# Moving the whole attention max-shift spread onto the Pool engine, with negation and hand-over per quad of heads

A Trainium2 kernel in raw Bass, reviewed for correctness before it was run.

## The reference

~~~python
import numpy as np
import jax
import jax.numpy as jnp
def _softmax(x, axis=-1):
    return jax.nn.softmax(x, axis=axis)
def _gelu(x):
    return jax.nn.gelu(x, approximate=True)
def _silu(x):
    return jax.nn.silu(x)
def _sigmoid(x):
    return jax.nn.sigmoid(x)
def _layernorm(x, axis=-1, eps=1e-05):
    m = jnp.mean(x, axis=axis, keepdims=True)
    v = jnp.var(x, axis=axis, keepdims=True)
    return (x - m) / jnp.sqrt(v + eps)
def _scatter_add(tgt, idx, src, axis=0):
    return tgt.at[idx].add(src)
def _segment_sum(src, seg, n):
    return jax.ops.segment_sum(src, seg, n)
kernel_name = 'mk_pixart_resid_d1_seqx_r8_bc4d80'
def setup_inputs(seed: int=0):
    np.random.seed(seed)
    _w = jnp.asarray
    def _rec_inputs():
        import jax
        import jax.numpy as jnp
        _rk = jax.random.key(seed)
        x = 7.22e-05 + 1 * jax.random.normal(jax.random.fold_in(_rk, 1), (16, 128, 128), jnp.float32)
        _lenS = 128 - jax.random.randint(jax.random.fold_in(_rk, 7), (16,), 0, max(1, 128 // 4) + 1, jnp.int32)
        _lenS2 = 128 - jax.random.randint(jax.random.fold_in(_rk, 8), (16,), 0, max(1, 128 // 4) + 1, jnp.int32)
        _ctx_1024P = jax.random.normal(jax.random.fold_in(_rk, 11), (16, 16, 128), jnp.float32)
        _ctx_1024c = jax.random.dirichlet(jax.random.fold_in(_rk, 511), 0.3 * jnp.ones((16,), jnp.float32), (16, 128))
        _ctx_1024t = jnp.einsum('bsk,bkd->bsd', _ctx_1024c, _ctx_1024P)
        _ctx_1024t = _ctx_1024t * jax.lax.rsqrt(jnp.mean(jnp.square(_ctx_1024t)) + 1e-12) * 0.953939
        ctx_1024 = 5.54337e-07 + 0.0180436 * (_ctx_1024t + 0.3 * jax.random.normal(jax.random.fold_in(_rk, 611), (16, 128, 128), jnp.float32))
        cond_1024 = 0.000192168 + 0.0182672 * jax.random.normal(jax.random.fold_in(_rk, 12), (16, 128), jnp.float32)
        return (x, ctx_1024, cond_1024)
    x, ctx_1024, cond_1024 = _rec_inputs()
    def _L0_xcond_setup():
        import jax, jax.numpy as jnp
        import numpy as np
        B, S, H, L = (4, 256, 128, 4)
        CLAMP_LO, CLAMP_HI = (1e-08, 1.0 - 1e-08)
        LN_EPS = 1e-05
        def _linear_scan(a, b):
            def combine(left, right):
                al, bl = left
                ar, br = right
                return (ar * al, ar * bl + br)
            _, h = jax.lax.associative_scan(combine, (a, b), axis=1)
            return h
        def _mingru(x, Wz, bz, Wh, bh):
            z = jax.nn.sigmoid(jnp.einsum('bsi,hi->bsh', x, Wz) + bz)
            h_tilde = jnp.tanh(jnp.einsum('bsi,hi->bsh', x, Wh) + bh)
            a = jnp.clip(1.0 - z, CLAMP_LO, CLAMP_HI)
            return _linear_scan(a, z * h_tilde)
        def _layernorm(x, gamma, beta):
            mu = jnp.mean(x, axis=-1, keepdims=True)
            var = jnp.mean(jnp.square(x - mu), axis=-1, keepdims=True)
            return (x - mu) * jax.lax.rsqrt(var + LN_EPS) * gamma + beta
        def _stack(x, Wz, bz, Wh, bh, gamma, beta):
            h = x
            for i in range(L):
                h_new = _mingru(h, Wz[i], bz[i], Wh[i], bh[i])
                if i > 0:
                    h_new = h_new + h
                h = _layernorm(h_new, gamma, beta)
            return h
        key = jax.random.key(seed)
        ks = jax.random.split(key, 13)
        s = 1.0 / np.sqrt(H)
        u = lambda k, shape: jax.random.uniform(k, shape, jnp.float32, -s, s)
        return {'x': jax.random.normal(ks[0], (B, S, H), jnp.float32), 'fwd_Wz': u(ks[1], (L, H, H)), 'fwd_bz': u(ks[2], (L, H)), 'fwd_Wh': u(ks[3], (L, H, H)), 'fwd_bh': u(ks[4], (L, H)), 'bwd_Wz': u(ks[5], (L, H, H)), 'bwd_bz': u(ks[6], (L, H)), 'bwd_Wh': u(ks[7], (L, H, H)), 'bwd_bh': u(ks[8], (L, H)), 'fusion_W': u(ks[9], (H, 2 * H)), 'fusion_b': u(ks[10], (H,)), 'ln_gamma': jnp.ones((H,), jnp.float32), 'ln_beta': jnp.zeros((H,), jnp.float32)}
    _L0_xcond_all = _L0_xcond_setup()
    _L0_xcond_in = {k: v for k, v in _L0_xcond_all.items() if k in ('fusion_W', 'fusion_b', 'ln_gamma', 'ln_beta')}
    del _L0_xcond_all
    def _L0_ffn_setup():
        import jax, jax.numpy as jnp
        import numpy as np
        D_MODEL = 128
        N_HEAD = 16
        HEAD_DIM = D_MODEL // N_HEAD
        D_FF = 512
        N_EXPERTS = 4
        EPS = 1e-05
        def _layer_norm(x, gamma, beta):
            mu = jnp.mean(x, axis=-1, keepdims=True)
            var = jnp.mean((x - mu) ** 2, axis=-1, keepdims=True)
            return (x - mu) / jnp.sqrt(var + EPS) * gamma + beta
        key = jax.random.key(seed)
        ks = jax.random.split(key, 20)
        f32 = jnp.float32
        sc = 1.0 / np.sqrt(D_MODEL)
        scf = 1.0 / np.sqrt(D_FF)
        return {'src': jax.random.normal(ks[0], (4, 64, D_MODEL), f32), 'Wq': jax.random.normal(ks[1], (D_MODEL, D_MODEL), f32) * sc, 'bq': jnp.zeros((D_MODEL,), f32), 'Wk': jax.random.normal(ks[2], (D_MODEL, D_MODEL), f32) * sc, 'bk': jnp.zeros((D_MODEL,), f32), 'Wv': jax.random.normal(ks[3], (D_MODEL, D_MODEL), f32) * sc, 'bv': jnp.zeros((D_MODEL,), f32), 'Wo': jax.random.normal(ks[4], (D_MODEL, D_MODEL), f32) * sc, 'bo': jnp.zeros((D_MODEL,), f32), 'router_w': jax.random.normal(ks[5], (D_MODEL, 1), f32) * 0.05, 'router_b': jnp.zeros((1,), f32), 'W1': jax.random.normal(ks[6], (N_EXPERTS, D_MODEL, D_FF), f32) * sc, 'b1': jnp.zeros((N_EXPERTS, D_FF), f32), 'W2': jax.random.normal(ks[7], (N_EXPERTS, D_FF, D_MODEL), f32) * scf, 'b2': jnp.zeros((N_EXPERTS, D_MODEL), f32), 'ln1_g': jnp.ones((D_MODEL,), f32), 'ln1_b': jnp.zeros((D_MODEL,), f32), 'ln2_g': jnp.ones((D_MODEL,), f32), 'ln2_b': jnp.zeros((D_MODEL,), f32)}
    _L0_ffn_all = _L0_ffn_setup()
    _L0_ffn_in = {k: v for k, v in _L0_ffn_all.items() if k in ('Wq', 'bq', 'Wk', 'bk', 'Wv', 'bv', 'Wo', 'bo', 'router_w', 'router_b', 'W1', 'b1', 'W2', 'b2', 'ln1_g', 'ln1_b', 'ln2_g', 'ln2_b')}
    del _L0_ffn_all
    return {'x': x, 'ctx_1024': ctx_1024, 'cond_1024': cond_1024, 'L0_xcond_fusion_W': _L0_xcond_in['fusion_W'], 'L0_xcond_fusion_b': _L0_xcond_in['fusion_b'], 'L0_xcond_ln_gamma': _L0_xcond_in['ln_gamma'], 'L0_xcond_ln_beta': _L0_xcond_in['ln_beta'], 'L0_ffn_Wq': _L0_ffn_in['Wq'], 'L0_ffn_bq': _L0_ffn_in['bq'], 'L0_ffn_Wk': _L0_ffn_in['Wk'], 'L0_ffn_bk': _L0_ffn_in['bk'], 'L0_ffn_Wv': _L0_ffn_in['Wv'], 'L0_ffn_bv': _L0_ffn_in['bv'], 'L0_ffn_Wo': _L0_ffn_in['Wo'], 'L0_ffn_bo': _L0_ffn_in['bo'], 'L0_ffn_router_w': _L0_ffn_in['router_w'], 'L0_ffn_router_b': _L0_ffn_in['router_b'], 'L0_ffn_W1': _L0_ffn_in['W1'], 'L0_ffn_b1': _L0_ffn_in['b1'], 'L0_ffn_W2': _L0_ffn_in['W2'], 'L0_ffn_b2': _L0_ffn_in['b2'], 'L0_ffn_ln1_g': _L0_ffn_in['ln1_g'], 'L0_ffn_ln1_b': _L0_ffn_in['ln1_b'], 'L0_ffn_ln2_g': _L0_ffn_in['ln2_g'], 'L0_ffn_ln2_b': _L0_ffn_in['ln2_b']}
def reference(x, ctx_1024, cond_1024, L0_xcond_fusion_W, L0_xcond_fusion_b, L0_xcond_ln_gamma, L0_xcond_ln_beta, L0_ffn_Wq, L0_ffn_bq, L0_ffn_Wk, L0_ffn_bk, L0_ffn_Wv, L0_ffn_bv, L0_ffn_Wo, L0_ffn_bo, L0_ffn_router_w, L0_ffn_router_b, L0_ffn_W1, L0_ffn_b1, L0_ffn_W2, L0_ffn_b2, L0_ffn_ln1_g, L0_ffn_ln1_b, L0_ffn_ln2_g, L0_ffn_ln2_b):
    import jax
    import jax.numpy as jnp
    def _L0_xcond_ref(x, fwd_Wz, fwd_bz, fwd_Wh, fwd_bh, bwd_Wz, bwd_bz, bwd_Wh, bwd_bh, fusion_W, fusion_b, ln_gamma, ln_beta):
        import jax, jax.numpy as jnp
        import numpy as np
        B, S, H, L = (4, 256, 128, 4)
        CLAMP_LO, CLAMP_HI = (1e-08, 1.0 - 1e-08)
        LN_EPS = 1e-05
        def _linear_scan(a, b):
            def combine(left, right):
                al, bl = left
                ar, br = right
                return (ar * al, ar * bl + br)
            _, h = jax.lax.associative_scan(combine, (a, b), axis=1)
            return h
        def _mingru(x, Wz, bz, Wh, bh):
            z = jax.nn.sigmoid(jnp.einsum('bsi,hi->bsh', x, Wz) + bz)
            h_tilde = jnp.tanh(jnp.einsum('bsi,hi->bsh', x, Wh) + bh)
            a = jnp.clip(1.0 - z, CLAMP_LO, CLAMP_HI)
            return _linear_scan(a, z * h_tilde)
        def _layernorm(x, gamma, beta):
            mu = jnp.mean(x, axis=-1, keepdims=True)
            var = jnp.mean(jnp.square(x - mu), axis=-1, keepdims=True)
            return (x - mu) * jax.lax.rsqrt(var + LN_EPS) * gamma + beta
        def _stack(x, Wz, bz, Wh, bh, gamma, beta):
            h = x
            for i in range(L):
                h_new = _mingru(h, Wz[i], bz[i], Wh[i], bh[i])
                if i > 0:
                    h_new = h_new + h
                h = _layernorm(h_new, gamma, beta)
            return h
        h_fwd = _stack(x, fwd_Wz, fwd_bz, fwd_Wh, fwd_bh, ln_gamma, ln_beta)
        h_bwd = _stack(jnp.flip(x, axis=1), bwd_Wz, bwd_bz, bwd_Wh, bwd_bh, ln_gamma, ln_beta)
        h_bwd = jnp.flip(h_bwd, axis=1)
        h_comb = jnp.concatenate([h_fwd, h_bwd], axis=-1)
        return jnp.einsum('bsi,hi->bsh', h_comb, fusion_W) + fusion_b
    def _L0_ffn_ref(src, Wq, bq, Wk, bk, Wv, bv, Wo, bo, router_w, router_b, W1, b1, W2, b2, ln1_g, ln1_b, ln2_g, ln2_b):
        import jax, jax.numpy as jnp
        import numpy as np
        D_MODEL = 128
        N_HEAD = 16
        HEAD_DIM = D_MODEL // N_HEAD
        D_FF = 512
        N_EXPERTS = 4
        EPS = 1e-05
        def _layer_norm(x, gamma, beta):
            mu = jnp.mean(x, axis=-1, keepdims=True)
            var = jnp.mean((x - mu) ** 2, axis=-1, keepdims=True)
            return (x - mu) / jnp.sqrt(var + EPS) * gamma + beta
        B, T, _ = src.shape
        q = (src @ Wq + bq).reshape(B, T, N_HEAD, HEAD_DIM)
        k = (src @ Wk + bk).reshape(B, T, N_HEAD, HEAD_DIM)
        v = (src @ Wv + bv).reshape(B, T, N_HEAD, HEAD_DIM)
        scale = HEAD_DIM ** (-0.5)
        scores = jnp.einsum('bqhd,bkhd->bhqk', q, k) * scale
        probs = jax.nn.softmax(scores, axis=-1)
        attn = jnp.einsum('bhqk,bkhd->bqhd', probs, v).reshape(B, T, D_MODEL)
        attn = attn @ Wo + bo
        x = _layer_norm(src + attn, ln1_g, ln1_b)
        keys = (x @ router_w + router_b)[..., 0]
        expert_idx = jnp.remainder(jnp.floor(keys).astype(jnp.int32), N_EXPERTS)
        ff_out = jnp.zeros_like(x)
        for e in range(N_EXPERTS):
            h = jax.nn.relu(x @ W1[e] + b1[e])
            y = h @ W2[e] + b2[e]
            ff_out = ff_out + jnp.where((expert_idx == e)[..., None], y, 0.0)
        return _layer_norm(x + ff_out, ln2_g, ln2_b)
    x = x + _L0_xcond_ref(_layernorm(x, axis=-1), ctx_1024, cond_1024, ctx_1024, cond_1024, ctx_1024, cond_1024, ctx_1024, cond_1024, L0_xcond_fusion_W, L0_xcond_fusion_b, L0_xcond_ln_gamma, L0_xcond_ln_beta)
    x = x + _L0_ffn_ref(_layernorm(x, axis=-1), L0_ffn_Wq, L0_ffn_bq, L0_ffn_Wk, L0_ffn_bk, L0_ffn_Wv, L0_ffn_bv, L0_ffn_Wo, L0_ffn_bo, L0_ffn_router_w, L0_ffn_router_b, L0_ffn_W1, L0_ffn_b1, L0_ffn_W2, L0_ffn_b2, L0_ffn_ln1_g, L0_ffn_ln1_b, L0_ffn_ln2_g, L0_ffn_ln2_b)
    return x
_drawn_inputs = setup_inputs
def setup_inputs(seed=0):
    import zlib
    import numpy as np
    out = dict(_drawn_inputs(seed))
    spreads = {'L0_xcond_ln_gamma': (1.0, 0.2),
     'L0_xcond_ln_beta': (0.0, 0.1),
     'L0_ffn_bq': (0.0, 0.1),
     'L0_ffn_bk': (0.0, 0.8),
     'L0_ffn_bv': (0.0, 0.1),
     'L0_ffn_bo': (0.0, 0.1),
     'L0_ffn_b1': (0.0, 0.331),
     'L0_ffn_b2': (0.0, 0.1),
     'L0_ffn_ln1_g': (1.0, 0.2),
     'L0_ffn_ln1_b': (0.0, 0.1),
     'L0_ffn_ln2_g': (1.0, 0.2),
     'L0_ffn_ln2_b': (0.0, 0.1)}
    factors = {}
    for name, (base, spread) in spreads.items():
        noise = np.random.default_rng([zlib.crc32(name.encode()), seed]).standard_normal(out[name].shape)
        drawn = base * np.exp(spread * noise) if base else spread * noise
        out[name] = jnp.asarray(drawn.astype(out[name].dtype))
    for name, factor in factors.items():
        out[name] = (out[name] * factor).astype(out[name].dtype)
    return out
~~~

## The kernel before

This version passed the check below.

Parts that the change does not touch are left out, as marked.

~~~python
from contextlib import ExitStack
import concourse.bass as bass
from concourse import mybir
F32 = mybir.dt.float32
BF16 = mybir.dt.bfloat16
F32R = mybir.dt.float32r
I32 = mybir.dt.int32
U32 = mybir.dt.uint32
ALU = mybir.AluOpType
ACT = mybir.ActivationFunctionType
AX = mybir.AxisListType
P = 128
CHUNK = 512
TPC = CHUNK // P
LAYERS = 4
NHEAD = 16
HD = P // NHEAD
NE = 4
DFF = 512
FC = DFF // P
EPS = 1e-5
CLAMP_LO, CLAMP_HI = 1e-8, 1.0 - 1e-8
RSQRT_MAGIC = float(0x5F1FFF77)
RSQRT_STEPS = ((0.7038757896311395, 1.6818510386049268), (0.50000015752812, 1.5000004725843))
VPITCH = 2048 + 128
R_COND, R_GAMMA, R_BETA, R_FB, R_BQ, R_BK, R_G1, R_B1LN, R_B1 = 0, 4, 5, 6, 7, 8, 9, 10, 11
NVEC = R_B1 + NE * FC
STEPS = 8
QUADS_ACT, QUADS_DVE = ((0, 2), (2, 0), (3, 1)), ((1, 3),)
SHIFTS_POOL = (2, 3)
PAIRS = STEPS // 2
def build(nc, x, ctx_w, cond, fusion_w, fusion_b, ln_gamma, ln_beta, wq, bq, wk, bk, wv, bv, wo, bo,
          router_w, router_b, w1, b1, w2, b2, ln1_g, ln1_b, ln2_g, ln2_b, out):
    B, S, D = x.shape
    NT = B
    NG = NT // TPC
    assert (S, D) == (P, P) and NT % TPC == 0
    SCALE = float(HD) ** -0.5
    with ExitStack() as stack:
        def sb(name, shape, dt=F32):
            return stack.enter_context(nc.sbuf_tensor(name, shape, dt))
        def sem(name):
            return stack.enter_context(nc.semaphore(name))
        bank = [stack.enter_context(nc.psum_tensor(f"bank{i}", [P, 512], F32)) for i in range(8)]
        x_rows = sb("x_rows", [P, NT, P])
        ident = sb("ident", [P, P])
        rw_s = sb("rw_s", [P, 1])
        ident_bf = sb("ident_bf", [P, P], BF16)
        head_mask = sb("head_mask", [P, NHEAD])
        quad_mask = sb("quad_mask", [P, 4])
        sel_k = sb("sel_k", [P, 4, 6, 32], F32R)
        sel_q = sb("sel_q", [P, 4, 5, 32], F32R)
        ctx_rows = sb("ctx_rows", [P, LAYERS, P])
        gate_wT = sb("gate_wT", [P, LAYERS, P + 1])
        gate_cur = sb("gate_cur", [P, P + 1])
        fw_rows = sb("fw_rows", [P, 2, P])
        fwT = sb("fwT", [P, 2, P])
        vec_rows = sb("vec_rows", [NVEC, P])
        vec = sb("vec", [P, NVEC])
        wq_s, wk_s, wv_s, wo_s = (sb(n, [P, P]) for n in ("wq_s", "wk_s", "wv_s", "wo_s"))
        w1_hi, w1_lo = (sb(n, [P, NE, DFF], F32R) for n in ("w1_hi", "w1_lo"))
        w2_s = sb("w2_s", [P, NE, FC, P])
        rb_bc = sb("rb_bc", [P, 1])
# ... lines 64 to 69 left out
        with nc.sbuf_tensor("work", [P, NHEAD, CHUNK], F32) as work:
            pass
        q_m = sb("q_m", [P, NHEAD, CHUNK], F32R)
        b_buf, s_buf = work[:, 0:4, :], work[:, 4:8, :]
        n_buf = work[:, 8:12, :].rearrange("p k (t c) -> p k t c", c=P)
# ... lines 75 to 83 left out
        q_hi, q_lo, k_hi, k_lo = (sb(n, [P, CHUNK], F32R) for n in ("q_hi", "q_lo", "k_hi", "k_lo"))
        k_st = sb("k_st", [P, NHEAD // 4, CHUNK], F32R)
        v_z = sb("v_z", [P, TPC, VPITCH])
        def v_blocks(off):
            return v_z[:, :, off:off + 8 * 136].rearrange("p t (h y) -> p t h y", y=136)[:, :, :, 0:HD]
        v_dims = (v_blocks(0), v_blocks(1024 + 64))
        def ones_in_v(t):
            return v_blocks(64)[:, t], v_blocks(1024)[:, t]
        mx = sb("mx", [P, 2, NHEAD])
        mneg = sb("mneg", [P, 2, NHEAD], BF16)
        ones_bf = sb("ones_bf", [P, P], BF16)
        probs = sb("probs", [P, 2, NHEAD, P])
        diag = [h[d][:, 0:CHUNK].bitcast(BF16).rearrange("p (i q) -> p i q", q=P) for d in range(2)]
        def diag_of(j):
            return diag[j // 2][:, 4 * (j % 2):4 * (j % 2) + 4, :]
        w1_in = probs[:, 0, :, :].rearrange("p (e a) q -> p e (a q)", e=NE)
# ... lines 100 to 119 left out
        ks_p ks_act ks_dve qs_p qm_act qm_dve xnb_r
        sc_p mx_r mneg_r diag_r st_p exp_r pv_p sums_r att_r wo_p r1_r xh1_r xh1T_p xaT_s xa_hi_r xa_lo_r key_p mask_r
        maskT_p maskT_s b2_p hid_p relu_r y_p ym_r acc0_r acc_r xh2_r fin_pool o_r dve2""".split()
        s = {n: sem(n) for n in names}
# ... lines 124 to 128 left out
        def chunk_of(k):
            c = (k % STEPS) // 2
            return slice(c * CHUNK, (c + 1) * CHUNK)
        class Chain:
            def __init__(self, eng, sm, base=0):
                self.eng, self.sm, self.base, self.n = eng, sm, base, 0
            def mark(self, ins):
                ins.then_inc(self.sm, 1)
                self.n += 1
            def then(self, ins):
                self.mark(ins)
                self.eng.wait_ge(self.sm, self.base + self.n)
        def wait(eng, name, value):
            if not isinstance(value, int) or value > 0:
                eng.wait_ge(s[name], value)
        def token_stats(dve, ch, src, slot, first=0, between=None):
            for i in range(TPC):
                last = dve.bn_stats(st[:, slot, first + i, :], src(i))
# ... lines 147 to 150 left out
        class Coefficients:
            LINKS = 12
            def __init__(self, dve, ch, slot, n, at=0):
                self.dve, self.ch, self.i = dve, ch, at
                self.before = ch.n
                self.mean_var = [st[:, slot, 0:n, j] for j in (1, 2, 4, 5)]
# ... lines 157 to 168 left out
            def link(self, i):
# ... lines 170 to 175 left out
                    dve.tensor_tensor(mdif, even_m, odd_m, ALU.subtract)
                    return dve.scalar_tensor_tensor(out=m2, in0=even_v, scalar=P * EPS, in1=odd_v,
                                                    op0=ALU.add, op1=ALU.add)
                if i == 1:
                    return dve.scalar_tensor_tensor(out=w, in0=mdif, scalar=0.25, in1=mdif,
                                                    op0=ALU.mult, op1=ALU.mult)
                if i == 2:
                    return dve.scalar_tensor_tensor(out=v, in0=m2, scalar=1.0 / P, in1=w,
                                                    op0=ALU.mult, op1=ALU.add)
                if i == 3:
                    return dve.tensor_scalar(w.bitcast(U32), v.bitcast(U32), 1, None, ALU.logical_shift_right)
                if i == 4:
                    return dve.tensor_scalar(y.bitcast(I32), w.bitcast(I32), -1.0, RSQRT_MAGIC,
                                             ALU.mult, ALU.add)
                if i < 11:
                    step, j = divmod(i - 5, 3)
                    half, one_and_half = RSQRT_STEPS[step]
                    if j == 0:
                        return dve.scalar_tensor_tensor(out=w, in0=y, scalar=-half, in1=y,
                                                        op0=ALU.mult, op1=ALU.mult)
                    if j == 1:
                        return dve.tensor_tensor(w, w, v, ALU.mult)
                    return dve.scalar_tensor_tensor(out=self.rstd if step else y, in0=w, scalar=one_and_half,
                                                    in1=y, op0=ALU.add, op1=ALU.mult)
                return dve.scalar_tensor_tensor(out=self.nmr, in0=msum, scalar=-0.5, in1=self.rstd,
                                                op0=ALU.mult, op1=ALU.mult)
        def normalise(dve, dst, src, slot, first=0, between=None):
            for i in range(TPC):
                last = dve.tensor_scalar(dst(i), src(i), co[:, slot, 0, first + i:first + i + 1],
                                         co[:, slot, 1, first + i:first + i + 1], ALU.mult, ALU.add)
                if between and i < TPC - 1:
                    between()
            return last
        def spread_shift(eng, g, t):
            if not isinstance(g, int) or g or t:
                eng.wait_ge(s["st_p"], NHEAD * g + 4 * t)
            for j in range(4):
                eng.tensor_tensor(diag_of(j), ident_bf[:, :].unsqueeze(1).to_broadcast([P, 4, P]),
                                  mneg[:, t % 2, 4 * j:4 * j + 4].unsqueeze(2).to_broadcast([P, 4, P]),
                                  ALU.mult).then_inc(s["diag_r"], 1)
        def u_bank(k, layer0):
            return bank[(k // 2) % 2 if layer0 else k % 2]
        def rows_bank(k):
            return bank[2 + k % 4]
        def cols_bank(k):
            return bank[6 + k % 2]
        block = stack.enter_context(nc.Block())
        @block.sync
        def _(sp):
            xr = x.rearrange("b s d -> s b d")
            r = 0
            for v in (cond[0:LAYERS, :], ln_gamma, ln_beta, fusion_b, bq, bk, ln1_g, ln1_b,
                      b1.rearrange("e (c d) -> (e c) d", d=P)):
                v2 = v if len(v.shape) == 2 else v.rearrange("(o d) -> o d", o=1)
                if r == 0:
                    sp.dma_start(x_rows[:, 0:TPC, :], xr[:, 0:TPC, :]).then_inc(x_in[0], 16)
                    sp.dma_start(ctx_rows[:, :, :], ctx_w[0:LAYERS].rearrange("l h i -> h l i")).then_inc(s["ctx_in"], 16)
                sp.dma_start(vec_rows[r:r + v2.shape[0], :], v2).then_inc(s["vec_in"], 16)
                r += v2.shape[0]
            for c in range(1, NG):
                sp.dma_start(x_rows[:, TPC * c:TPC * (c + 1), :], xr[:, TPC * c:TPC * (c + 1), :]).then_inc(x_in[c], 16)
            sp.dma_start(fw_rows[:, :, :], fusion_w.rearrange("h (a i) -> h a i", a=2)).then_inc(s["fw_in"], 16)
            for t, w in ((wq_s, wq), (wk_s, wk), (wv_s, wv), (wo_s, wo)):
                sp.dma_start(t[:, :], w).then_inc(s["attw_in"], 16)
            for t, v in ((bv_bc, bv), (bo_bc, bo), (g2_bc, ln2_g), (b2ln_bc, ln2_b), (rb_bc, router_b)):
                sp.dma_start(t[:, :], v.rearrange("(o d) -> o d", o=1).to_broadcast([P, v.shape[0]])).then_inc(s["bc_in"], 16)
            sp.dma_start(rw_s[:, :], router_w).then_inc(s["rw_in"], 16)
            sp.wait_ge(s["pool_init"], 1)
            for t in range(TPC):
                sp.dma_start(b2_blk[NE * t:NE * t + NE, t, :], b2).then_inc(s["b2_in"], 16)
            sp.dma_start(w1_in, w1.rearrange("e d f -> d e f")).then_inc(s["w1_in"], 16)
            for e in range(NE):
                sp.dma_start(w2_s[:, e, :, :], w2[e].rearrange("(c f) d -> f c d", f=P)).then_inc(s["w2_in"], 16)
# ... lines 249 to 254 left out
        def _(pool):
            pool.memset(ident[:, :], 0.0).then_inc(s["ident_done"], 1)
            pool.memset(ident_bf[:, :], 0.0).then_inc(s["ident_done"], 1)
            pool.wait_ge(s["ident_done"], 2)
            for m in (ident[:, :], ident_bf[:, :]):
                pool.affine_select(out=m, in_=m, compare_op=ALU.not_equal, fill=1.0, base=0,
                                   pattern=[[-1, P]], channel_multiplier=1).then_inc(s["ident_done"], 1)
# ... lines 262 to 268 left out
            def decay(l, k, dirs=1):
# ... lines 270 to 272 left out
                pool.tensor_tensor(b_buf[:, i, :], z_buf[:, i, :], t_buf[:, i, :],
                                   ALU.mult).then_inc(s["decay"], dirs)
                for d in ((k % 2,) if dirs == 1 else (0, 1)):
                    keep = slice(1, P) if d == 0 else slice(0, P - 1)
                    pool.tensor_scalar(a_buf[d][:, (k // 2) % 2, :, keep], tiles(z_buf[:, i, :])[:, :, keep],
                                       -1.0, 1.0, ALU.mult, ALU.add).then_inc(s["decay"], 1)
            for k in range(0, STEPS, 2):
                decay(0, k, dirs=2)
# ... lines 281 to 290 left out
            for e in range(NE):
                pool.tensor_scalar(w1_hi[:, e, :], w1_in[:, e, :], 1.0, 1.0, ALU.mult, ALU.mult).then_inc(s["w1_split"], 1)
            for e in range(NE):
                pool.wait_ge(s["w1_split"], NE + e)
                pool.tensor_tensor(w1_lo[:, e, :], w1_in[:, e, :], w1_hi[:, e, :].bitcast(F32),
                                   ALU.subtract).then_inc(s["w1_split"], 1)
            pool.wait_ge(s["bc_in"], 16 * 5)
            def residual(g):
                pool.wait_ge(s["xn_r"], g + 1)
                wait(pool, "r1_r", g)
                pool.tensor_tensor(xnb[:, :, :], xn[:, :, :], bo_bc[:, :].unsqueeze(1).to_broadcast([P, TPC, P]),
                                   ALU.add).then_inc(s["xnb_r"], 1)
            def add_expert(g, e):
                pool.wait_ge(s["ym_r"], NE * g + e + 1)
                if e == 1:
                    pool.wait_ge(s["acc0_r"], g + 1)
                else:
                    pool.wait_ge(s["acc_r"], (NE - 1) * g + e - 1)
                pool.tensor_tensor(acc[:, :, :], acc[:, :, :], ym[:, e % 2, :, :],
                                   ALU.add).then_inc(s["acc_r"], 1)
            def finish(g, last=False):
                pool.wait_ge(s["x1_r"], g + 1)
                pool.tensor_tensor(x1b[:, :, :], x_rows[:, bass.ds(g * TPC, TPC), :],
                                   b2ln_bc[:, :].unsqueeze(1).to_broadcast([P, TPC, P]),
                                   ALU.add).then_inc(s["fin_pool"], 1)
                if last:
                    return
                pool.wait_ge(s["xh2_r"], g + 1)
                wait(pool, "out_done", 16 * g)
                pool.tensor_tensor(o_s[:, :, :], xh2[:, :, :], g2_bc[:, :].unsqueeze(1).to_broadcast([P, TPC, P]),
                                   ALU.mult).then_inc(s["fin_pool"], 1)
                pool.wait_ge(s["fin_pool"], 2 * g + 2)
                pool.tensor_tensor(o_s[:, :, :], o_s[:, :, :], x1b[:, :, :], ALU.add).then_inc(s["o_r"], 1)
            def group(g, moe=True):
                def shift(t):
                    if t in SHIFTS_POOL:
                        pool.wait_ge(s["mneg_r"], TPC * g + t + 1)
                        spread_shift(pool, g, t)
                shift(1)
                residual(g)
                shift(2)
                if moe:
                    add_expert(g - 1, 1)
                shift(3)
                if moe:
                    add_expert(g - 1, 2)
                    add_expert(g - 1, 3)
                    finish(g - 1)
            group(0, moe=False)
            with pool.Fori(1, NG - 1) as g:
                group(g)
            group(NG - 1)
            for e in range(1, NE - 1):
                add_expert(NG - 1, e)
            finish(NG - 1, last=True)
        @block.tensor
        def _(pe):
            def turn(dst, src, n=P):
                return pe.transpose(dst, src, ident[0:n, 0:n])
            pe.wait_ge(s["ident_done"], 4)
            pe.wait_ge(s["ctx_in"], 16)
            for l in range(LAYERS):
                last = turn(bank[0][:, l * P:(l + 1) * P], ctx_rows[:, l, :])
            last.then_inc(s["prep_T"], 1)
            pe.wait_ge(s["vec_in"], 16 * 9)
            turn(bank[1][:, 0:NVEC], vec_rows[:, :], NVEC).then_inc(s["prep_T"], 1)
            def turn_x(c):
                pe.wait_ge(s["x_norm"], c + 1)
                for t in range(TPC):
                    last = turn(rows_bank(c)[:, t * P:(t + 1) * P], n_buf[:, c, t, :])
                last.then_inc(s["x_rowsT"], 1)
            def gate_in(l, k, layer0=False):
                n = l * STEPS + k
                if layer0:
                    wait(pe, "gated", n - 2)
                    pe.wait_ge(s["x_cols"], k // 2 + 1)
                    pe.matmul(u_bank(k, True)[:, :], gate_wT[:, 0, 0:P], xT[:, chunk_of(k)],
                              start=True, stop=True).then_inc(s["u_ready"], 2)
                    return
                if k == 0:
                    pe.wait_ge(s["w_cur"], l)
                wait(pe, "gated", n - 1)
                wait(pe, "h_ready", n - STEPS + 1)
                pe.matmul(u_bank(k, False)[:, :], gate_cur[:, 0:P], h[k % 2][:, chunk_of(k)],
                          start=True, stop=True).then_inc(s["u_ready"], 1)
            def to_rows(l, k):
                n, m = l * STEPS + k, l * (STEPS // 2) + k // 2
                if isinstance(l, int) and l == 0 and k < 4:
                    pe.wait_ge(s["x_cols"], k + 1)
                wait(pe, "s_ready", n + 1)
                wait(pe, "n_dve" if k % 2 == 0 else "n_act", m - 1)
                src = h[k % 2][:, chunk_of(k)]
                for t in range(TPC):
# ... lines 384 to 389 left out
            def to_cols(l, k):
                n, m = l * STEPS + k, l * (STEPS // 2) + k // 2
                wait(pe, "n_dve" if k % 2 == 0 else "n_act", m + 1)
                wait(pe, "h_ready", n - 1)
                for t in range(TPC):
# ... lines 395 to 399 left out
            def window(l, j, first=0, last=PAIRS, gates=True, layer0=False):
                if first <= j - 2 < last:
                    to_rows(l, 2 * j - 3)
                if gates:
                    gate_in(l, 2 * j, layer0)
                    if not layer0:
                        gate_in(l, 2 * j + 1)
                if first <= j - 3 < last:
# ... lines 408 to 443 left out
            def stack_keys(g):
                pe.wait_ge(s["k_lo_r"], g + 1)
                if isinstance(g, int) and g == 0:
                    pe.wait_ge(s["q_lo_r"], 1)
                wait(pe, "mx_r", NHEAD * g)
                wait(pe, "exp_r", NHEAD * g)
                for j in range(4):
                    for at, src in ((2, k_hi), (0, k_lo)):
                        w = sel_k[:, j, at:at + 4, :].rearrange("p b c -> p (b c)")
                        last = pe.matmul(bank[j][:, :], w, src[:, :], start=(at > 0), stop=(at == 0))
                    last.then_inc(s["ks_p"], 1)
            def stack_queries(g):
# ... lines 456 to 458 left out
                for j, b in enumerate((2, 3, 0, 1)):
                    for at, src in ((1, q_hi), (0, q_lo)):
                        w = sel_q[:, j, at:at + 4, :].rearrange("p b c -> p (b c)")
                        last = pe.matmul(bank[b][:, :], w, src[:, :], start=(at > 0), stop=(at == 0))
                    last.then_inc(s["qs_p"], 1)
            def values(g, dst=bank[7]):
# ... lines 465 to 469 left out
            def score_for_max(g, t, j):
                if t == 0 and j == 0:
                    pe.wait_ge(s["qm_act"], len(QUADS_ACT) * (g + 1))
                    pe.wait_ge(s["qm_dve"], len(QUADS_DVE) * (g + 1))
                wait(pe, "mx_r", NHEAD * g + 4 * t + j - 1)
                for i in range(4):
                    last = pe.matmul(bank[j % 2][:, i * P:(i + 1) * P], q_m[:, 4 * j + i, t * P:(t + 1) * P],
                                     k_st[:, j, t * P:(t + 1) * P], start=True, stop=True)
                last.then_inc(s["sc_p"], 1)
            def shifted_scores(g, t):
                for j in range(4):
                    wait(pe, "exp_r", NHEAD * g + 4 * t + j - 1)
                    dst = bank[2 + j % 2]
                    k_t, q_t = k_st[:, j, t * P:(t + 1) * P], q_m[:, 4 * j:4 * j + 4, t * P:(t + 1) * P]
                    pe.matmul(dst[:, :], k_t, q_t, start=True, stop=False, skip_group_check=True)
                    pe.wait_ge(s["diag_r"], NHEAD * g + 4 * t + j + 1)
                    last = pe.matmul(dst[:, :], ones_bf[:, :], diag_of(j), start=False, stop=True, skip_group_check=True)
                    last.then_inc(s["st_p"], 1)
                    if t < TPC - 1:
                        score_for_max(g, t + 1, j)
            def weighted_values(g, t, moe):
                pe.wait_ge(s["exp_r"], NHEAD * g + 4 * t + 4)
                if t == 0:
                    pe.wait_ge(s["v_r"], g + 1)
                    if moe:
                        pe.wait_ge(s["acc0_r"], g)
                else:
                    pe.wait_ge(s["att_r"], TPC * g + t)
                for half in range(2):
# ... lines 499 to 533 left out
            def hidden(g, e, behind=(), flip=0, pieces=range(FC)):
                for c in pieces:
# ... lines 536 to 542 left out
                    if e == 0 and c == 0:
                        pe.wait_ge(s["xa_lo_r"], g + 1)
                    pe.matmul(dst[:, :], w1_hi[:, e, at], xa_lo[:, :], start=False, stop=True).then_inc(s["hid_p"], 1)
            def expert_out(g, e, t):
                if t == 0:
# ... lines 548 to 555 left out
            def expert(g, e):
                for t in range(TPC):
                    expert_out(g, e, t)
            def group(g, moe=True, more=True):
                m = g - 1
                shifted_scores(g, 0)
# ... lines 562 to 660 left out
        def _(act):
# ... lines 662 to 743 left out
            def exps(g, t):
                wait(act, "pv_p", TPC * g + t - 1)
                for j in range(4):
                    act.wait_ge(s["st_p"], NHEAD * g + 4 * t + j + 1)
                    act.activation(probs[:, t % 2, 4 * j:4 * j + 4, :], tiles(bank[2 + j % 2][:, :]), ACT.Exp,
                                   scale=SCALE).then_inc(s["exp_r"], 1)
# ... lines 750 to 763 left out
            def mask_rows(g):
                act.wait_ge(s["maskT_p"], g + 1)
                act.activation(maskT[:, :], bank[5][0:TPC * NE, 0:P], ACT.Identity).then_inc(s["maskT_s"], 1)
            def group(g, moe=True, more=True):
                m = g - 1
                exps(g, 0)
# ... lines 770 to 822 left out
        def _(dve):
# ... lines 824 to 842 left out
            for blocks, n, value in ((sel_k[:, :, 0:2, :], 2, 0.0), (sel_k[:, :, 4:6, :], 2, 0.0), (sel_k[:, :, 2:4, :], 2, 1.0),
                                     (sel_q[:, :, 0::2, :], 3, 0.0), (sel_q[:, :, 1::2, :], 2, 1.0)):
                eye = ident[:, :].rearrange("p (j c) -> p j c", c=32).unsqueeze(2).to_broadcast([P, 4, n, 32])
                last = dve.tensor_scalar(blocks, eye, value, None, ALU.mult)
            last.then_inc(s["mask_done"], 1)
            dve.wait_ge(s["pool_init"], 5)
            def clip(ch, l, k, layer0=False):
                n, d = l * STEPS + k, k % 2
                a = a_buf[d][:, (k // 2) % 2, :, slice(1, P) if d == 0 else slice(0, P - 1)]
                wait(dve, "decay", 2 * (n + (2 if layer0 and d == 0 else 1)))
                ch.mark(dve.tensor_scalar(a, a, CLAMP_LO, CLAMP_HI, ALU.max, ALU.min))
                return ch.n
            def scan(ch, l, k, clipped, layer0=False):
                n, d, i = l * STEPS + k, k % 2, ((k - k % 2) if layer0 else k) % 4
                dve.wait_ge(ch.sm, ch.base + clipped)
                wait(dve, "rows_ready", n - 3)
                a = a_buf[d][:, (k // 2) % 2, :, :].rearrange("p t c -> p (t c)")
                b, out_s = b_buf[:, i, :], s_buf[:, k % 4, :]
                if d:
                    a, b, out_s = a[:, ::-1], b[:, ::-1], out_s[:, ::-1]
                dve.tensor_tensor_scan(out_s, a, b, 0.0, ALU.mult, ALU.add).then_inc(s["s_ready"], 1)
            def stats(ch, l, k, between):
                wait(dve, "rows_ready", l * STEPS + k + 1)
                token_stats(dve, ch, lambda i: rows_bank(k)[:, i * P:(i + 1) * P], (k // 2) % 2, TPC * (k % 2),
                            between)
            def norm(l, k, between):
                wait(dve, "coef", l * PAIRS + k // 2 + 1)
                if isinstance(l, int) and l == 0:
                    dve.wait_ge(s["x_rowsT"], NG)
                wait(dve, "cols_ready", l * STEPS + k - 3)
                normalise(dve, lambda i: n_buf[:, k % 4, i, :], lambda i: rows_bank(k)[:, i * P:(i + 1) * P],
                          (k // 2) % 2, between=between).then_inc(s["n_dve"], 1)
            SPLIT = 7
            def window(ch, l, j, first=0, last=PAIRS, scans=True, layer0=False, side=None):
                old = new = None
                if first <= j - 2 < last:
                    wait(dve, "n_act", l * PAIRS + j - 3)
                    old = Coefficients(dve, ch, j % 2, 2 * TPC, at=SPLIT)
                def old_link():
                    if old and old.i < old.LINKS:
# ... lines 883 to 910 left out
            for j in range(PAIRS):
                links = x_stats((3,)) if j == 0 else None
                window(ch, 0, j, layer0=True, side=links)
                if j == 0:
                    x_norm((3,), links)
            PER_LAYER = 2 * STEPS + PAIRS * (Coefficients.LINKS - 1)
# ... lines 917 to 922 left out
            class Norm:
                LINKS = Coefficients.LINKS
# ... lines 925 to 944 left out
                wait(dve, "xnb_r", g)
                norm.finish(ch, lambda i: xn[:, i, :], "xn_r")
            ch = Chain(dve, s["dve1"], before + (LAYERS - 1) * PER_LAYER)
            window(ch, LAYERS - 1, PAIRS, scans=False)
            front = front_rows(ch, 0, fused=bank[1])
            window(ch, LAYERS - 1, PAIRS + 1, scans=False, side=front)
            finish_front(ch, 0, front)
            def low_parts(g, q_bank=bank[6], k_bank=bank[7]):
                for lo, hi, src, bias, ready, done in ((k_lo, k_hi, k_bank, R_BK, "k_hi_r", "k_lo_r"),
                                                       (q_lo, q_hi, q_bank, R_BQ, "q_hi_r", "q_lo_r")):
                    dve.wait_ge(s[ready], g + 1)
                    dve.scalar_tensor_tensor(out=lo[:, :], in0=src[:, :], scalar=col(bias), in1=hi[:, :].bitcast(F32),
                                             op0=ALU.add, op1=ALU.subtract).then_inc(s[done], 1)
            def key_stacks(g):
                for j in (1, 3):
                    dve.wait_ge(s["ks_p"], 4 * g + j + 1)
                    dve.tensor_copy(k_st[:, j, :], bank[j][:, :]).then_inc(s["ks_dve"], 1)
            def query_heads(g):
                for j, b in QUADS_DVE:
                    dve.wait_ge(s["qs_p"], 4 * g + j + 1)
                    for i in range(4):
                        last = dve.tensor_scalar(q_m[:, 4 * j + i, :], bank[b][:, :], quad_mask[:, i:i + 1], None,
                                                 ALU.mult)
                    last.then_inc(s["qm_dve"], 1)
            def value_rows(g, src_bank=bank[7]):
                dve.wait_ge(s["v_p"], g + 1)
                for half, dst in enumerate(v_dims):
                    at = slice(64 * half, 64 * half + 64)
                    src = tiles(src_bank[:, :])[:, :, at].rearrange("p t (h y) -> p t h y", y=HD)
                    bias = bv_bc[:, at].rearrange("p (h y) -> p h y", y=HD).unsqueeze(1).to_broadcast([P, TPC, 8, HD])
                    last = dve.tensor_tensor(dst, src, bias, ALU.add)
                last.then_inc(s["v_r"], 1)
            def maxima(g, t, between=no_link):
                for j in range(4):
                    dve.wait_ge(s["sc_p"], NHEAD * g + 4 * t + j + 1)
                    dve.reduce_max(mx[:, t % 2, 4 * j:4 * j + 4], tiles(bank[j % 2][:, :]),
                                   AX.X).then_inc(s["mx_r"], 1)
                    between()
                dve.wait_ge(s["mx_r"], NHEAD * g + 4 * t + 4)
                wait(dve, "diag_r", NHEAD * g + 4 * t - 4)
                dve.tensor_scalar(mneg[:, t % 2, :], mx[:, t % 2, :], -1.0, None, ALU.mult).then_inc(s["mneg_r"], 1)
                if t not in SHIFTS_POOL:
                    dve.wait_ge(s["mneg_r"], TPC * g + t + 1)
                    spread_shift(dve, g, t)
            def attended(ch, g, t, between=no_link):
                dve.wait_ge(s["sums_r"], TPC * g + t + 1)
                if t == 0:
                    wait(dve, "wo_p", g)
                ch.mark(dve.reciprocal(sums[:, :], sums[:, :]))
                between()
                dve.wait_ge(ch.sm, ch.base + ch.n)
                at = slice(t * P, (t + 1) * P)
                dve.tensor_tensor(att[0:64, at], bank[4][0:64, 0:P], sums[64:128, :], ALU.mult)
                dve.tensor_tensor(att[64:128, at], bank[4][64:128, P:2 * P], sums[0:64, :],
                                  ALU.mult).then_inc(s["att_r"], 1)
            def first_norm(ch, g):
                dve.wait_ge(s["wo_p"], g + 1)
                dve.wait_ge(s["xnb_r"], g + 1)
                dve.tensor_tensor(r1[:, :, :], tiles(bank[4][:, :]), xnb[:, :, :], ALU.add).then_inc(s["r1_r"], 1)
                dve.wait_ge(s["r1_r"], g + 1)
                return Norm(ch, lambda i: r1[:, i, :])
            def floor(ch, dst, src, flag):
                ch.then(dve.tensor_copy(ki[:, :], src))
                ch.then(dve.tensor_copy(dst, ki[:, :]))
                ch.then(dve.tensor_tensor(flag, dst, src, ALU.is_gt))
                ch.then(dve.tensor_tensor(dst, dst, flag, ALU.subtract))
            def xa_low(g):
                dve.wait_ge(s["xa_hi_r"], g + 1)
                dve.tensor_tensor(xa_lo[:, :], xaT[:, :], xa_hi[:, :].bitcast(F32), ALU.subtract).then_inc(s["xa_lo_r"], 1)
            def route(ch, g):
                dve.wait_ge(s["key_p"], g + 1)
                ch.then(dve.tensor_scalar(key[:, :], bank[5][:, 0:TPC], rb_bc[:, :], None, ALU.add))
                fl, quarter, fq, flag = (kf[:, i, :] for i in range(4))
                floor(ch, fl, key[:, :], flag)
                ch.then(dve.tensor_scalar(quarter, fl, 1.0 / NE, None, ALU.mult))
                floor(ch, fq, quarter, flag)
                ch.then(dve.scalar_tensor_tensor(out=fl, in0=fq, scalar=-float(NE), in1=fl, op0=ALU.mult, op1=ALU.add))
                wait(dve, "maskT_p", g)
                for e in range(NE):
                    last = dve.tensor_scalar(mask[:, :, e], fl, float(e), None, ALU.is_equal)
                last.then_inc(s["mask_r"], 1)
            def masked(g, e):
# ... lines 1027 to 1029 left out
                dve.tensor_tensor(ym[:, e % 2, :, :], tiles(bank[5][:, :]),
                                  mask[:, :, e:e + 1].to_broadcast([P, TPC, P]), ALU.mult).then_inc(s["ym_r"], 1)
            def first_expert(g):
                masked(g, 0)
# ... lines 1034 to 1039 left out
            def finish_second(ch, g, norm):
                wait(dve, "o_r", g)
                dve.wait_ge(s["xh1T_p"], min(g + 2, NG) if isinstance(g, int) else g + 2)
                norm.finish(ch, lambda i: xh2[:, i, :], "xh2_r")
            def group(ch, g, moe=True, more=True):
                m = g - 1
                maxima(g, 1)
                if moe:
                    first_expert(m)
                maxima(g, 2)
                norm = front_rows(ch, g + 1) if more else None
                link = norm.link if more else no_link
                attended(ch, g, 0, between=link)
                link()
# ... lines 1054 to 1078 left out
                route(ch, g)
                norm = second_norm(ch, m) if moe else None
                if more:
                    maxima(g + 1, 0, between=norm.link if moe else no_link)
                if moe:
                    finish_second(ch, m, norm)
# ... lines 1085 to 1093 left out
            value_rows(0)
            group(ch, 0, moe=False)
            before, PER_GROUP = ch.n, 3 * (Norm.LINKS + 1) + 1 + TPC + 11
            with dve.Fori(1, NG - 1) as g:
                ch = Chain(dve, s["dve2"], (g - 1) * PER_GROUP + before)
                group(ch, g)
                assert ch.n == PER_GROUP, ch.n
            ch = Chain(dve, s["dve2"], before + (NG - 2) * PER_GROUP)
            group(ch, NG - 1, more=False)
            first_expert(NG - 1)
            for e in range(1, NE):
# ... lines 1105 to 1110 left out
            dve.wait_ge(s["out_done"], 16 * (NG - 1))
            ch.then(dve.tensor_tensor(o_s[:, :, :], xh2[:, :, :], g2_bc[:, :].unsqueeze(1).to_broadcast([P, TPC, P]),
                                      ALU.mult))
            dve.wait_ge(s["fin_pool"], 2 * NG - 1)
            dve.tensor_tensor(o_s[:, :, :], o_s[:, :, :], x1b[:, :, :], ALU.add).then_inc(s["o_r"], 1)
_P = "L0_ffn_"
_INS = ["x", "ctx_1024", "cond_1024", "L0_xcond_fusion_W", "L0_xcond_fusion_b", "L0_xcond_ln_gamma",
# ... lines 1118 to 1120 left out
def kernel(**inputs):
# ... lines 1122 to 1127 left out
    for name in _INS:
        a = _np.ascontiguousarray(inputs[name])
        arrays[f"in_{name}_dram"] = a
        args.append(nc.dram_tensor(f"in_{name}_dram", a.shape, _mybir.dt.from_np(a.dtype), kind="ExternalInput").ap())
    shape = _np.shape(inputs["x"])
    args.append(nc.dram_tensor("out_dram", shape, _mybir.dt.float32, kind="ExternalOutput").ap())
# ... lines 1134 to 1137 left out
~~~

## The change

The softmax shift is applied by a matmul of ones against diagonal blocks built from the negated row maxima. Until now DVE built those blocks for token tiles 0 and 1 and Pool for tiles 2 and 3, and the maxima of all sixteen heads were negated in one instruction. This version gives every block to Pool and has DVE negate each quad of four heads by itself, for quads 0 to 2 right behind the next quad's reduction. Pool can then build one quad while DVE reduces a later one, and each diagonal block is reused as soon as its own matmul has read it.

~~~diff
--- before.py
+++ after.py
@@ -26,9 +26,8 @@
 R_COND, R_GAMMA, R_BETA, R_FB, R_BQ, R_BK, R_G1, R_B1LN, R_B1 = 0, 4, 5, 6, 7, 8, 9, 10, 11
 NVEC = R_B1 + NE * FC
 STEPS = 8
 QUADS_ACT, QUADS_DVE = ((0, 2), (2, 0), (3, 1)), ((1, 3),)
-SHIFTS_POOL = (2, 3)
 PAIRS = STEPS // 2
 def build(nc, x, ctx_w, cond, fusion_w, fusion_b, ln_gamma, ln_beta, wq, bq, wk, bk, wv, bv, wo, bo,
           router_w, router_b, w1, b1, w2, b2, ln1_g, ln1_b, ln2_g, ln2_b, out):
     B, S, D = x.shape
@@ -205,15 +204,8 @@
                                          co[:, slot, 1, first + i:first + i + 1], ALU.mult, ALU.add)
                 if between and i < TPC - 1:
                     between()
             return last
-        def spread_shift(eng, g, t):
-            if not isinstance(g, int) or g or t:
-                eng.wait_ge(s["st_p"], NHEAD * g + 4 * t)
-            for j in range(4):
-                eng.tensor_tensor(diag_of(j), ident_bf[:, :].unsqueeze(1).to_broadcast([P, 4, P]),
-                                  mneg[:, t % 2, 4 * j:4 * j + 4].unsqueeze(2).to_broadcast([P, 4, P]),
-                                  ALU.mult).then_inc(s["diag_r"], 1)
         def u_bank(k, layer0):
             return bank[(k // 2) % 2 if layer0 else k % 2]
         def rows_bank(k):
             return bank[2 + k % 4]
@@ -320,27 +312,34 @@
                 pool.tensor_tensor(o_s[:, :, :], xh2[:, :, :], g2_bc[:, :].unsqueeze(1).to_broadcast([P, TPC, P]),
                                    ALU.mult).then_inc(s["fin_pool"], 1)
                 pool.wait_ge(s["fin_pool"], 2 * g + 2)
                 pool.tensor_tensor(o_s[:, :, :], o_s[:, :, :], x1b[:, :, :], ALU.add).then_inc(s["o_r"], 1)
-            def group(g, moe=True):
-                def shift(t):
-                    if t in SHIFTS_POOL:
-                        pool.wait_ge(s["mneg_r"], TPC * g + t + 1)
-                        spread_shift(pool, g, t)
-                shift(1)
+            def spread_shift(g, t):
+                for j in range(4):
+                    pool.wait_ge(s["mneg_r"], NHEAD * g + 4 * t + j + 1)
+                    wait(pool, "st_p", NHEAD * g + 4 * t + j - 3)
+                    pool.tensor_tensor(diag_of(j), ident_bf[:, :].unsqueeze(1).to_broadcast([P, 4, P]),
+                                       mneg[:, t % 2, 4 * j:4 * j + 4].unsqueeze(2).to_broadcast([P, 4, P]),
+                                       ALU.mult).then_inc(s["diag_r"], 1)
+            def group(g, moe=True, more=True):
+                spread_shift(g, 1)
                 residual(g)
-                shift(2)
+                spread_shift(g, 2)
                 if moe:
                     add_expert(g - 1, 1)
-                shift(3)
+                spread_shift(g, 3)
                 if moe:
                     add_expert(g - 1, 2)
                     add_expert(g - 1, 3)
+                if more:
+                    spread_shift(g + 1, 0)
+                if moe:
                     finish(g - 1)
+            spread_shift(0, 0)
             group(0, moe=False)
             with pool.Fori(1, NG - 1) as g:
                 group(g)
-            group(NG - 1)
+            group(NG - 1, more=False)
             for e in range(1, NE - 1):
                 add_expert(NG - 1, e)
             finish(NG - 1, last=True)
         @block.tensor
@@ -974,19 +973,22 @@
                     bias = bv_bc[:, at].rearrange("p (h y) -> p h y", y=HD).unsqueeze(1).to_broadcast([P, TPC, 8, HD])
                     last = dve.tensor_tensor(dst, src, bias, ALU.add)
                 last.then_inc(s["v_r"], 1)
             def maxima(g, t, between=no_link):
+                def negate(j):
+                    at = slice(4 * j, 4 * j + 4)
+                    dve.wait_ge(s["mx_r"], NHEAD * g + 4 * t + j + 1)
+                    dve.tensor_scalar(mneg[:, t % 2, at], mx[:, t % 2, at], -1.0, None, ALU.mult).then_inc(s["mneg_r"], 1)
                 for j in range(4):
                     dve.wait_ge(s["sc_p"], NHEAD * g + 4 * t + j + 1)
                     dve.reduce_max(mx[:, t % 2, 4 * j:4 * j + 4], tiles(bank[j % 2][:, :]),
                                    AX.X).then_inc(s["mx_r"], 1)
                     between()
-                dve.wait_ge(s["mx_r"], NHEAD * g + 4 * t + 4)
-                wait(dve, "diag_r", NHEAD * g + 4 * t - 4)
-                dve.tensor_scalar(mneg[:, t % 2, :], mx[:, t % 2, :], -1.0, None, ALU.mult).then_inc(s["mneg_r"], 1)
-                if t not in SHIFTS_POOL:
-                    dve.wait_ge(s["mneg_r"], TPC * g + t + 1)
-                    spread_shift(dve, g, t)
+                    if j == 0:
+                        wait(dve, "diag_r", NHEAD * g + 4 * t - 4)
+                    else:
+                        negate(j - 1)
+                negate(3)
             def attended(ch, g, t, between=no_link):
                 dve.wait_ge(s["sums_r"], TPC * g + t + 1)
                 if t == 0:
                     wait(dve, "wo_p", g)
~~~

## The check

The check is the build for the chip, then a run in the instruction-level simulator with its race detector on. The run must end, and the outputs must be finite and agree with the reference within bounds. The ways it can end:

A. it passes
B. a data race: two accesses to the same memory (SBUF, PSUM or DRAM) that nothing orders, a PSUM bank conflict among them
C. a semaphore race: a wait that different increments can meet, or an increment or clear that is not ordered with a wait and can change what the wait sees
D. deadlock or hang: instructions wait on each other for ever, whether the build finds the cycle, the simulator stops, or the run times out
E. NaN or inf turns up in an output or on the way
F. wrong values: finite, but they differ from the reference by more than the check allows
G. a read of memory that was never written or still holds another tile's data, or an access out of bounds
H. the build refuses the kernel: no space, an operand or instruction that the hardware rules do not allow, or a check of the builder such as low-precision accumulation
I. the chip stops the program with an error

## The review, before the run

Index the work by n = 16g + 4t + j, for group g, token tile t and head quad j.

**mneg_r counts.** `negate(j)` now increments once per quad, so sixteen times per group. Pool waits for `NHEAD * g + 4 * t + j + 1`, which is n+1. In `maxima`, the trips j = 1, 2, 3 run `negate(0..2)` and `negate(3)` follows the loop, so there are four per call. DVE is the only engine that increments it. Safe.

**diag blocks, reuse.** `diag_of(j)` was last read by the matmul with index n−4, whose completion brings `st_p` to n−3. Pool waits for `NHEAD * g + 4 * t + j - 3`, exactly that. For g = t = 0 the value is at most 0 and `wait` skips it. The four blocks are disjoint 1 KiB ranges per partition, so Pool may write one while PE reads another.

**diag blocks, first write.** They lie over `h`. `spread_shift(0, 0)` waits on `mneg_r`, which follows `sc_p`. PE issues that after its last use of the first `CHUNK` columns of `h`, where the blocks lie. The same chain orders the reads of `ident_bf` behind `ident_done`.

**diag_r.** PE waits for n+1. Pool is now the only incrementer, in the order (0,0), (0,1), … (3,3). The trips check out with NG = 4. There is one call before `group(0)`, then tiles 1–3 of each group. The `g + 1` call runs for groups 0, 1 and 2, and `more=False` stops it in group 3. That makes 64 increments, none missing or repeated.

**mneg slots.** Slot t%2 was last read by Pool for tile t−2, which ends at diag_r = 16g+4t−4. DVE waits for that value at j = 0, before its first `negate`. For (g+1, 0) it is 16g+12, the end of `spread_shift(g, 2)`. Safe.

**mx.** `negate(j)` waits for `mx_r` n+1, so the read after write on DVE is covered. The overwrite two tiles later waits for `sc_p`. Within a group PE reaches that score only after the diagonal matmul of the tile before, which needed that tile's negation. Across groups the `exp_r` wait in `stack_keys` gives the same order.

**PSUM.** `score_for_max` still waits for the reduction two quads back on `bank[j % 2]`. `shifted_scores` still waits for `exp_r`. Neither relied on DVE having finished all four maxima before the first diagonal block.

**Deadlock, the place that deserves the least trust.** Pool is in order, and `residual(g)` now stands behind `spread_shift(g, 1)`. That shift needs only `maxima(g, 1)`, first in DVE's group, and PE's `shifted_scores(g, 0)`, first in PE's group. The later users of `xnb_r`, `first_norm(g)` and the finish of front g+1, come after `maxima(g, 1)` on DVE.

`spread_shift(g + 1, 0)` stands before `finish(g - 1)`. DVE runs `maxima(g + 1, 0)` before `finish_second(m)`, so the two orders agree. Of Pool, `finish_second(m)` asks only for `o_r` of the previous finish, which Pool issued a group earlier.

`finish(g - 2)` now gates `spread_shift(g, 1)`. It needs `xh2_r` from DVE's group g−1. The `xh1T_p` value needed there precedes the `key_p` that `route(g - 1)` has already awaited. No cycle appears. The order of `add_expert` against tiles 2 and 3 is unchanged.

**Lost ordering.** DVE no longer waits on `st_p`. The `sc_p` waits imply the same PE progress, because each score matmul follows the corresponding shifted matmul in PE order.

**Numerics, shapes, build.** The bf16 product with the identity is the same operation that Pool already ran for tiles 2 and 3. Negation by quads gives the same values. `maxima` marks nothing on the DVE chain, so `PER_GROUP` stands. The wait expressions have forms already used in these loops.

What remains is the omitted code: a leftover use of `mneg_r` at its old scale, or a hidden DVE wait that contradicts Pool's order.

Chances: A 87%, B 4%, C 1%, D 5%, E 0.5%, F 1%, G 0.5%, H 1%, I 0%.
Forecast: A.

## The result

The version passed the check.

## Which parts matter

Each of these was run through the same check:

- the change without its part at lines 209 to 215 (from `def spread_shift(eng, g, t):`) of the kernel before: passed the check

## Why

The check passed. The reasons below are read from the printed code. No run took away a wait, so none shows which waits are needed.

**Diagonal blocks.** Write n = 16g + 4t + j. Pool writes `diag_of(j)`, and PE reads it in the second matmul of `shifted_scores`. The previous reader of a block is the matmul with index n−4, and its completion brings `st_p` to n−3. Pool waits for `NHEAD * g + 4 * t + j - 3`, which is that value. In the first tile it is at most 0, and `wait` skips it. The `mneg_r` wait gives the same order by a longer way. For t ≥ 1 the score matmul behind that negation is issued on PE after matmul n−4, and matmuls complete in program order; for t = 0 of a later group `stack_keys` has waited for `exp_r`. So the printed lines do not show that the `st_p` wait is needed by itself.

**mneg_r.** The semaphore now counts quads: four per `maxima` call, sixteen per group. Pool's wait moved to the same scale, `NHEAD * g + 4 * t + j + 1`. Left at the old `TPC * g + t + 1`, it would be met before most quads were negated (not run).

**Trips.** With B = 16, NG is 4, and the Pool loop runs g = 1 and 2. Tile 0 of group 0 is built before `group(0)`. Groups 0, 1 and 2 each build tile 0 of the next group, and `more=False` stops group 3. That makes 4 + 4·12 + 3·4 = 64 increments of `diag_r`, against 64 waits on PE. Without `more=False`, Pool would wait for `mneg_r` at 65 while DVE gives only 64, and the kernel would hang (not run).

**One incrementer.** Before, DVE and Pool both incremented `diag_r`, and the `st_p` waits kept their turns apart. Now only Pool does, in the order in which PE waits.

**mneg and mx reuse.** Before rewriting slot t%2, DVE waits for `diag_r` at 16g + 4t − 4, the end of Pool's reads for the tile two earlier. That wait now stands after the first reduction, but it cannot hold DVE up. For t ≥ 1, `sc_p` for quad 0 comes from a score matmul that PE issues after waiting for `diag_r` at 16g + 4t − 3. For t = 0 of a later group, `stack_keys` has waited for `exp_r` at 16g. The same PE order protects `mx`, which is rewritten two tiles later.

**Order on Pool.** `spread_shift(g, 1)` stands before `residual(g)`. It needs `maxima(g, 1)`, first in DVE's group, and `shifted_scores(g, 0)`, first in PE's. For g ≥ 1, PE's blocks for that tile were built in Pool's preceding group, ahead of any `finish` there. `spread_shift(g + 1, 0)` stands before `finish(g - 1)`, as `maxima(g + 1, 0)` stands before `finish_second(ch, m, norm)` on DVE. The two queues agree, so no cycle forms in the printed lines.

**Values.** The multiplication is the one Pool already ran for tiles 2 and 3, and negation by quads gives the same numbers.

**The part left out.** Keeping the old outer `spread_shift` also passed. In the changed code only Pool calls that name, and its own nested definition hides the outer one, so the deletion is only tidying.

**Not settled.** The issue site of the tile-0 score matmuls and parts of the PE, ACT and DVE groups are left out of the listing. No timing is shown, so nothing says whether the move saves time.

## On a chip

No chip run is shown. The ordering rests on completion semaphores and the new Pool instructions work partition by partition, so the code gives no reason for the values to differ there. The Trainium skill's "GPSIMD Engine Reference" says that a two-input elementwise op on that engine takes about twice VectorE's time and shares SBUF ports with it, so the speed of the move stays open.

## The review in hindsight

The forecast was right. The deciding step was putting every wait on one index, n. That fixed `mneg_r` at n+1, `st_p` at n−3 and `diag_r` at n+1, and the count of 64 over the loop trips closed the first and last groups. Comparing Pool's program order with DVE's answered the deadlock question, including the new gate of `finish(g - 2)` before `spread_shift(g, 1)`.

One reason was right but only partly argued. The review says that the `sc_p` waits stand in for the lost `st_p` waits "because each score matmul follows the corresponding shifted matmul in PE order". The printed code shows that directly for t ≥ 1, where `shifted_scores` issues `score_for_max(g, t + 1, j)`. For tile 0 the `exp_r` wait in `stack_keys` carries the order; the review used that wait for `mx` but not here.

It also did not ask whether the `diag_r` wait, moved up behind the first reduction, could block DVE earlier than before. The PE order shows that it cannot. Neither gap changed the result.

## What to carry to other kernels

When a semaphore's grain changes, here from one increment per tile to one per quad, rewrite every wait on it with a single running index and count the total over prologue, loop and last trip. When work moves to another in-order engine, compare that engine's new program order with its producers' and consumers' orders, and look for older work that now stands in front of the moved work. For every wait that the old engine loses, find the wait that still implies it, and treat the first tile of a group separately from the rest.
